# A change to a kernel

A Trainium2 kernel in raw Bass. Each change is traced through the code before it is run; then its result is given, and at the end why.

## The inputs

From the reference program:

~~~python
kernel_name = 'mk_adaln_d2_jaxref_r8_c8bb19'
~~~

The reference program's inputs, by name, type and shape:

~~~text
L0_attn_x: float32 [8, 512, 128]
L0_attn_w_qkv: float32 [128, 384]
L0_attn_w_proj: float32 [128, 128]
L0_attn_b_proj: float32 [128]
L0_ffn_gate_w: float32 [8, 128]
L0_ffn_expert_gate: float32 [8, 352, 128]
L0_ffn_expert_up: float32 [8, 352, 128]
L0_ffn_expert_down: float32 [8, 128, 352]
L0_ffn_shared_gate: float32 [352, 128]
L0_ffn_shared_up: float32 [352, 128]
L0_ffn_shared_down: float32 [128, 352]
L0_c: float32 [8, 128]
L0_wmod: float32 [128, 768]
L1_attn_w_qkv: float32 [128, 384]
L1_attn_w_proj: float32 [128, 128]
L1_attn_q_gamma: float32 [8]
L1_attn_q_beta: float32 [8]
L1_attn_k_gamma: float32 [8]
L1_attn_k_beta: float32 [8]
L1_ffn_wqkv: float32 [2, 128, 1536]
L1_ffn_q_scale: float32 [2, 64]
L1_ffn_k_scale: float32 [2, 64]
L1_ffn_wo: float32 [2, 512, 128]
L1_ffn_ln_g: float32 [2, 128]
L1_ffn_ln_b: float32 [2, 128]
L1_ffn_w1: float32 [2, 128, 682]
L1_ffn_b1: float32 [2, 682]
L1_ffn_w2: float32 [2, 341, 128]
L1_ffn_b2: float32 [2, 128]
L1_c: float32 [8, 128]
L1_wmod: float32 [128, 768]
~~~

## The kernel

This version passes the check below. Parts that the changes do not touch are left out, as marked.

~~~python
import numpy as np
import concourse.bass as bass
from concourse import mybir
from contextlib import ExitStack
F32 = mybir.dt.float32
BF16 = mybir.dt.bfloat16
U32 = mybir.dt.uint32
ALU = mybir.AluOpType
ACT = mybir.ActivationFunctionType
AX = mybir.AxisListType
B, S, C = 8, 512, 128
SLOTS = 2
NT = S // 128
H, DH = 16, 8
GRP = 4
NG = H // GRP
E, HID = 8, 352
CH = [128, 128, 96]
LH, LD, WIN = 8, 64, 64
DEPTH = 2
GH = 341
GC = [128, 128, 85]
# ... lines 23 to 27 left out
RING = 8
TURN = (2, 3, 0, 1)
def columns(sizes):
    at, out = 0, {}
    for name, n in sizes:
# ... lines 33 to 51 stand in the diff
MC, NM_ = columns(MOE_SIZES)
# ... lines 53 to 55 left out
def constants():
    t = {}
    t["ident"] = np.eye(128)
    t["center"] = np.eye(128) - 1.0 / 128
    blk = np.kron(np.ones((DH, DH)), np.eye(H)) / DH
# ... lines 61 to 67 stand in the diff
    t["sel4"] = sel
    t["iota8"] = np.tile(np.arange(E), (128, 1))
    f4 = np.float32
    tok = np.arange(S, dtype=f4)
    inv = (f4(1.0) / f4(10000.0) ** (np.arange(0, DH, 2, dtype=f4) / f4(DH))).astype(f4)
    fr = tok[None, :] * inv[:, None]
    cos, sin = np.cos(fr), np.sin(fr)
# ... lines 75 to 77 left out
    inv = (f4(1.0) / f4(10000.0) ** (half / f4(LD))).astype(f4)
    fr = tok[None, :] * inv[:, None]
# ... lines 80 to 104 stand in the diff
    i, j = np.arange(128)[:, None], np.arange(192)[None, :] - 64
    out[:, SC["mask"][0]:SC["mask"][1]] = np.where((i < j) | (i > j + WIN), MASKED, 0.0)
    return out
def schedule(only_head):
# ... lines 109 to 127 left out
    moe.update({10: [("g", 1)], 13: [("c", 1)], 29: [("lc", 2, 0)], 30: [("ls", 2, 0)], 31: [("lb", 2, 0)],
                32: [("p", 1, 0, 0), ("p", 1, 0, 1), ("hs", 0)], 33: [("v", 1, 0)], 34: [("hr", 0)],
                35: [("hb", 0, 0), ("hb", 0, 1)]})
# ... lines 131 to 151 stand in the diff
    end = [("o", 0), f[0], head[0], f[1], head[1], f[2], head[2], f[3], head[3], f[4], f[5], *head[4:6], f[6],
# ... lines 153 to 182 left out
    where, count, turn, k, both = {}, [0, 0], 0, 0, True
    before = {}
    for step in order:
        if step[0] == "s":
            continue
        if step[0] in ("one bank", "two banks"):
# ... lines 189 to 197 left out
def adaln_kernel(nc, x, consts, sel, ones, att_w, moe_w, ffn_w, vec, cT, wmod, out):
    ctx = ExitStack()
    with ctx:
        def sb(name, shape, dt=F32):
            return ctx.enter_context(nc.sbuf_tensor(name, shape, dt))
        sems = []
        def sem(name):
            s = ctx.enter_context(nc.semaphore(name))
            sems.append(s)
            return s
        banks = ctx.enter_context(nc.psum_tensor("banks", [128, 8, 512], F32))
        bank = [banks[:, i, :] for i in range(8)]
# ... lines 210 to 218 left out
        def K(n):
            return cst[:, CC[n][0]:CC[n][1]]
# ... lines 221 to 224 left out
        def FW(n, d):
            return fw[:, FC[f"{n}{d}"][0]:FC[f"{n}{d}"][1]]
        def V_(n):
            return vc[:, VC[n][0]:VC[n][1]]
        def MOD(l, j, u):
            return modu[:, 7 * l + j, u:u + 1]
        def SEL(n):
            return selb[:, SC[n][0]:SC[n][1]]
        ident = K("ident")
        identb = SEL("ident")
        mask2 = SEL("mask").unsqueeze(1).to_broadcast([128, 2, 192])
        X = [sb(f"X{u}", [128, S]) for u in range(SLOTS)]
        Hh = [sb(f"H{u}", [128, S]) for u in range(SLOTS)]
        G = [sb(f"G{u}", [128, S]) for u in range(SLOTS)]
        SH = [sb(f"SH{u}", [128, S]) for u in range(SLOTS)]
        XC = [sb(f"XC{u}", [128, S]) for u in range(SLOTS)]
        SQ = [sb(f"SQ{u}", [128, S]) for u in range(SLOTS)]
        ve = sb("ve", [128, SLOTS, NT])
# ... lines 243 to 248 stand in the diff
        def part(n):
            a = cur[0]
            cur[0] += n
            assert cur[0] <= ARENA, cur[0]
            return ar[:, a:a + n]
# ... lines 254 to 284 left out
        lg, top, topf, comb, c2, w2v = (small(n) for n in (E, 8, 8, E, E, 2))
        topi = [a.bitcast(U32) for a in small(8)]
        s4 = [a.rearrange("p t e -> p (t e)") for a in small(1)]
        cur[0] = 0
# ... lines 289 to 295 stand in the diff
        pr = [p.rearrange("p (a j k) -> p a j k", a=2, j=2) for p in prf]
# ... lines 297 to 306 stand in the diff
        rows = [XC[u][:, :].bitcast(BF16)[:, 0:S] for u in range(SLOTS)]
        mx = [sb(f"mx{i}", [128, 16]) for i in range(2)]
# ... lines 309 to 311 left out
        lm = [sb(f"lm{i}", [128, 2, 2]) for i in range(3)]
# ... lines 313 to 325 left out
        with nc.Block() as block:
# ... lines 327 to 343 left out
            def _(pe):
# ... lines 345 to 352 left out
                    nc.tensor.matmul(bank[1][:, i * 128:(i + 1) * 128], AW(n), K("center8"),
                                     start=True, stop=True).then_inc(s_pe0, 1)
            @block.vector
            def _(dve):
                done = [0]
                def step(ins):
                    done[0] += 1
                    ins.then_inc(s_dve0, 1)
# ... lines 361 to 366 stand in the diff
                                           bank[0][:, 0:12 * B].rearrange("p (l j b) -> p l j b", l=2, j=6)))
                for j in (1, 4):
                    step(nc.vector.tensor_scalar(m[:, :, j, :], m[:, :, j, :], 1.0, None, ALU.add))
                for j in (2, 5):
# ... lines 371 to 375 left out
                    step(nc.vector.tensor_scalar(a, a, 0.25, None, ALU.max))
# ... lines 377 to 383 stand in the diff
        ln_rstd = sem("ln_rstd"); ln_h = sem("ln_h")
        at_sq = sem("at_sq"); at_sd = sem("at_sd")
        at_rs = sem("at_rs")
        sp_hi = sem("sp_hi"); sp_r = sem("sp_r"); sp_pool = sem("sp_pool"); sp_mid = sem("sp_mid"); sp_done = sem("sp_done")
        vaug_one = sem("vaug_one")
        st_wr = [sem(f"st_wr{u}") for u in range(SLOTS)]
        st_rd = [sem(f"st_rd{i}") for i in range(RING)]
        ones_rd = sem("ones_rd")
        a_mm = sem("a_mm"); a_mx = sem("a_mx"); m_spl = sem("m_spl"); m_row = sem("m_row")
        s_mm = sem("s_mm"); e_done = sem("e_done"); pv_done = sem("pv_done"); o_raw = sem("o_raw"); o_clear = sem("o_clear")
        den_rec = sem("den_rec")
        x_att = sem("x_att")
        gt_exp = sem("gt_exp"); gt_comb = sem("gt_comb")
        cb_wr = sem("cb_wr")
# ... lines 398 to 407 stand in the diff
        x_last = sem("x_last"); o_dma = sem("o_dma")
# ... lines 409 to 418 left out
        NW = SLOTS * NT * 2
# ... lines 420 to 425 stand in the diff
        def a_count(l, n, s):
            return l * NU * 16 + (n - 2 * l) * 16 + s
        def program(turn, only_head):
            start, att_steps, moe_steps, lp_steps, lw_steps, end_steps, STEP, bank6_steps = schedule(only_head)
            def read(engine, *name):
                _, b, n = STEP[name]
                engine.wait_ge(step_read[b], n + 1)
# ... lines 433 to 440 left out
            with nc.Block() as block:
# ... lines 442 to 522 left out
                def _(pe):
                    mm = nc.tensor.matmul
                    def to_rows(dst, u, k):
                        src = stp[u][:, :, :, :].rearrange("p t j k -> p (t j k)")
                        d = dst[0:3 * k, :].bitcast(BF16)
                        for t in range(NT):
                            r = nc.tensor.transpose(d[:, t * 128:(t + 1) * 128], src[:, t * 3 * k:(t + 1) * 3 * k], identb)
                        return r
# ... lines 531 to 537 left out
                    def step(kind, *a):
                        if kind == "s":
                            return
                        _, b, n = STEP[(kind, *a)]
# ... lines 542 to 548 stand in the diff
                            for t in range(NT):
                                r = nc.tensor.transpose(o[:, cols(t)], xin[u][:, 0, t, :], ident)
# ... lines 551 to 618 left out
                        elif kind == "g":
                            pe.wait_ge(ln_h, ln_n(1, u) + 1)
                            for t in range(NT):
                                r = mm(o[:, t * E:(t + 1) * E], Hh[u][:, cols(t)], MW("gate"), start=True, stop=True)
                        elif kind == "c":
# ... lines 624 to 636 stand in the diff
                                r = mm(o[:, :], FW("wo", a[0])[:, f * 128:(f + 1) * 128], qk[u][:, f, :],
                                       start=(f == 0), stop=(f == 3))
                        elif kind in ("fg", "fa"):
                            d, _, c = a
# ... lines 641 to 721 left out
                    def moe():
# ... lines 723 to 732 left out
                        for m, (u, e, c) in enumerate(units):
# ... lines 734 to 750 left out
                            for st in early(moe_steps.get(m, []), 2):
# ... lines 752 to 757 stand in the diff
                                pe.wait_ge(e_done, 2 * NU * 16)
                            if d and u == 0:
                                pe.wait_ge(l_ex, 4 * d * NW)
# ... lines 761 to 798 stand in the diff
                                o = bank[2 * (w % 2) + par][:, 0:384].rearrange("p (j k) -> p j k", j=2)
                                mm(o[:, :, lo:192], identb, mask2[:, :, lo:192], start=True, stop=False)
# ... lines 801 to 808 left out
                        def transposes(w):
                            t = w // 2 % 4
                            pe.wait_ge(l_p, d * NW + w + 1)
# ... lines 812 to 819 stand in the diff
                                    r = nc.tensor.transpose(bank[4][:, a:a + 128], pr[w % 3][:, par, j, 128:256], ident)
# ... lines 821 to 823 left out
                        def values(w):
                            u, t, hq = w // 8, w // 2 % 4, w % 2
# ... lines 826 to 830 left out
                            for j in range(2):
                                for first in ((True, False) if t else (True,)):
                                    for par in range(2):
# ... lines 834 to 838 left out
                                        else:
                                            r = mm(o[:, 0:64], vv[u][:, t - 1, h * LD:(h + 1) * LD],
# ... lines 841 to 849 stand in the diff
                            if w:
# ... lines 851 to 853 left out
                            transposes(w)
# ... lines 855 to 869 stand in the diff
                        attention(1)
                        for d in range(DEPTH):
                            local_layer(d)
                        pe.wait_ge(l_o, DEPTH * NW // 2)
# ... lines 874 to 876 left out
                def _(act):
                    fn = nc.scalar.activation
                    def step(kind, *a):
                        if kind == "s":
                            return split(*a)
                        k, b, _ = STEP[(kind, *a)]
# ... lines 883 to 891 left out
                        elif kind == "p" and a[0] == 1:
                            _, u, i = a
                            act.wait_ge(step_mm, k + 1)
                            fn((SQ[u], G[u])[i][:, :], o[:, :], ACT.Square).then_inc(at_sq, 1)
                            fn((qf, kf)[i][u], o[:, :], ACT.Copy).then_inc(step_read[b], 1)
                        elif kind == "v":
                            act.wait_ge(step_mm, k + 1)
                            act.wait_ge(vaug_one, at_n(a[0], u) + 1)
                            fn(vaug[u][:, :, :, 0:DH].rearrange("p t h c -> p (t h) c"),
                               o[:, :].rearrange("p (a c) -> p a c", c=DH), ACT.Copy).then_inc(step_read[b], 1)
# ... lines 902 to 908 stand in the diff
                        elif kind == "hb" and a[1] == 1:
                            split(1, a[0])
                        elif kind == "y":
                            act.wait_ge(step_mm, k + 1)
                            fn(XC[u][:, :], o[:, :], ACT.Identity, scale=MOD(a[0], 2, u), bias=MOD(a[0], 6, u)) \
                                .then_inc(step_read[b], 1)
# ... lines 915 to 920 left out
                        elif kind == "fg":
                            d, u, c = a
                            act.wait_ge(step_mm, k + 1)
                            fn(gated[u][c][0:GC[c], :], o[0:GC[c], :], ACT.Identity,
                               bias=V_(f"b1{d}")[0:GC[c], 3 + c:4 + c]).then_inc(step_read[b], 1)
# ... lines 926 to 957 left out
                    def evacuate(l, n):
                        u, g = divmod(n, NG)
                        act.wait_ge(pv_done, (l * NU + n + 1) * NT)
                        fn(raw[u][g], bank[5][:, :], ACT.Copy).then_inc(o_raw, 1)
                    def moe():
                        for m in range(SLOTS * (E + 1) * 3):
# ... lines 964 to 967 left out
                            fn(sl[u][m % 2][0:c, :], bank[2 * (m % 2)][0:c, :], ACT.Silu).then_inc(mo_sl, 1)
# ... lines 969 to 994 stand in the diff
                            if w >= 2:
                                act.wait_ge(l_pv, d * NW + w - 1)
                            if t:
                                fn(ptp[w % 2][:, 0:256].rearrange("p (h q) -> p h q", h=4),
                                   bank[5][:, :].rearrange("p (h q) -> p h q", h=4)[:, :, 0:64], ACT.Copy).then_inc(l_evp, 1)
                            fn(ptc[w % 2], bank[4][:, :], ACT.Copy).then_inc(l_ev, 1)
                        def output(w):
                            u, t = w // 8, w // 2 % 4
                            act.wait_ge(l_pv, d * NW + w + 1)
                            fn(qk[u][:, 0:4, t * 128:(t + 1) * 128],
                               bank[6][:, :].rearrange("p (f t) -> p f t", f=4), ACT.Copy).then_inc(l_o, 1)
                        for w in range(NW):
                            u, t, hq = w // 8, w // 2 % 4, w % 2
# ... lines 1008 to 1010 left out
# ... lines 1011 to 1020 stand in the diff
# ... lines 1021 to 1039 left out
                def _(dve):
                    tt, ts, stt = nc.vector.tensor_tensor, nc.vector.tensor_scalar, nc.vector.scalar_tensor_tensor
                    links = [0]
                    def link(ins):
                        links[0] += 1
                        ins.then_inc(dve_link, 1)
                        dve.wait_ge(dve_link, links[0])
                    def three_parts(u, k, done):
                        src = st128[:, u, 0:NT * k].rearrange("p (t k) -> p t k", t=NT)
                        r = strem[:, u, 0:NT * k].rearrange("p (t k) -> p t k", t=NT)
                        q = stp[u][:, :, :, :].rearrange("p t j k -> p (t j k)")[:, 0:NT * 3 * k] \
                            .rearrange("p (t j k) -> p t j k", t=NT, j=3)
                        link(nc.vector.tensor_copy(q[:, :, 0, :], src))
                        link(tt(r, src, q[:, :, 0, :], ALU.subtract))
                        link(nc.vector.tensor_copy(q[:, :, 1, :], r))
                        tt(q[:, :, 2, :], r, q[:, :, 1, :], ALU.subtract).then_inc(done, 1)
# ... lines 1056 to 1066 left out
                    def step(kind, *a):
# ... lines 1068 to 1145 left out
                        elif kind == "g":
# ... lines 1147 to 1166 left out
                            for j, dst in enumerate((comb[u], c2[u])):
# ... lines 1168 to 1177 stand in the diff
                            read(dve, kind, *a)
                            shift(u)
                        elif kind == "fa":
                            d, u, c = a
                            dve.wait_ge(step_mm, k + 1)
                            dve.wait_ge(w1_gl, (d * SLOTS + u) * 3 + c + 1)
                            stt(gated[u][c][0:GC[c], :], o[0:GC[c], :], V_(f"b1{d}")[0:GC[c], c:c + 1],
                                gated[u][c][0:GC[c], :], ALU.add, ALU.mult).then_inc(step_read[b], 1)
# ... lines 1186 to 1249 left out
                    def local_layer(d):
# ... lines 1251 to 1302 stand in the diff
                            lo = 64 if t else 128
                            dve.wait_ge(l_ex, 4 * (d * NW + w + 1))
                            link(nc.vector.reciprocal(lrec[w % 3][:, :, :], lsum[w % 3][:, :, :]))
                            for par in range(2):
                                for j in range(2):
# ... lines 1308 to 1316 stand in the diff
                            if w + 2 < NW:
                                maxima(w + 2)
                            for st in lw_steps[d].get((w - 1, 1), []):
# ... lines 1320 to 1327 stand in the diff
                        nc.vector.tensor_copy(modu[:, :, u:u + 1].rearrange("p k o -> p o k"),
# ... lines 1329 to 1343 left out
                def _(pool):
                    tt = nc.gpsimd.tensor_tensor
# ... lines 1346 to 1355 stand in the diff
                        nc.gpsimd.memset(vaug[u][:, :, :, DH:DH + 1], 1.0).then_inc(vaug_one, 1)
                    def scaled(m):
# ... lines 1358 to 1361 left out
                        tt(hx[u][e % 2], Hh[u][:, :], cb[m % 4], ALU.mult).then_inc(hx_ready, 1)
# ... lines 1363 to 1398 left out
                    norm_step(3, 0)
# ... lines 1400 to 1416 stand in the diff
            nc.gpsimd.sem_clear(range(first, last + 1))
# ... lines 1418 to 1421 left out
def lay_out(v):
# ... lines 1423 to 1427 left out
    def swapped(w, width):
        return np.roll(w.reshape(w.shape[0], -1, width), width // 2, axis=2).reshape(w.shape)
# ... lines 1430 to 1447 left out
    w = np.concatenate([f["L0_ffn_shared_down"][None], f["L0_ffn_expert_down"]]).transpose(2, 0, 1)
# ... lines 1449 to 1468 stand in the diff
        vec[f"b2{d}"] = col(f["L1_ffn_b2"][d])
    vec["bproj"] = col(f["L0_attn_b_proj"])
    for n, src in (("qg", "q_gamma"), ("qb", "q_beta"), ("kg", "k_gamma"), ("kb", "k_beta")):
        vec[n] = col(np.repeat(f["L1_attn_" + src], H))
    ffn_w = np.concatenate([ffn[n] for n, _ in FFN_SIZES], axis=1)
    vec = np.concatenate([vec[n] for n, _ in VEC_SIZES], axis=1)
    cT = np.concatenate([f["L0_c"].T, f["L1_c"].T], axis=1)
    wmod = np.stack([f["L0_wmod"], f["L1_wmod"]])
    ones = np.full((3, RING * S), 0x3F803F80, np.uint32).view(np.float32)
    return {"x": pad(f["L0_attn_x"], B + SLOTS), "consts": constants(), "sel": selectors(), "ones": ones, "att_w": att_w, "moe_w": moe_w,
            "ffn_w": ffn_w, "vec": vec, "cT": cT, "wmod": wmod}
def kernel(**inputs):
# ... lines 1481 to 1484 left out
    for name, a in lay_out(inputs).items():
        a = np.ascontiguousarray(a)
        arrays[f"in_{name}"] = a
        args.append(nc.dram_tensor(f"in_{name}", a.shape, mybir.dt.from_np(a.dtype), kind="ExternalInput").ap())
    args.append(nc.dram_tensor("out", (B, S, C), F32, kind="ExternalOutput").ap())
    adaln_kernel(nc, *args)
    return run_bass_kernel_spmd(nc, [arrays], core_ids=[0]).results[0]["out"]
~~~

## The check

Each version is built for the chip and then run in the instruction-level simulator with its race detector on. The run must end, and the outputs must be finite and agree with the reference within bounds. A version can fail by a data race, a semaphore race, a deadlock, NaN or inf, wrong values, a read of memory that it has not written, or a refusal by the build. The simulator fills memory that was never written with NaN and refuses most reads of bytes that still belong to an earlier tile.

## Change 1, to the kernel above

~~~diff
--- before.py
+++ after.py
@@ -33,19 +33,19 @@
         out[name] = (at, at + n)
         at += n
     return out, at
-CONST_SIZES = [("ident", 128), ("center", 128), ("center8", 128), ("inv", 1), ("blk16", H), ("blk2", 2),
-               ("sel4", GRP), ("iota8", E), ("cos", S), ("sin", S), ("xa", S), ("xb", S), ("xai", S),
-               ("xbi", S)]
-SEL_SIZES = [("o", NG * 128), ("h", 2 * 128), ("n", 4 * 128), ("ident", 128), ("mask", 192)]
+CONST_SIZES = [("ident", 128), ("center", 128), ("center8", 128), ("inv", 1), ("blk16", H),
+               ("sel4", GRP), ("iota8", E), ("cos", S), ("sin", S), ("xa", NT * LD),
+               ("xb", NT * LD), ("xai", NT * LD), ("xbi", NT * LD)]
+SEL_SIZES = [("o", NG * 128), ("h", 2 * 128), ("ident", 128), ("mask", 192)]
 ATT_SIZES = [("q0", 128), ("qr0", 128), ("k0", 128), ("kr0", 128), ("v0", 128), ("qT1", 128),
              ("kT1", 128), ("v1", 128), ("p0", NG * 128), ("p1", NG * 128)]
 MOE_SIZES = [("gate", E), ("g", (E + 1) * HID), ("u", (E + 1) * HID), ("d", (E + 1) * 3 * 128)]
 QKV = 4 * 128
-FFN_ONE = [("q", QKV), ("qr", QKV), ("k", QKV), ("kr", QKV), ("v", QKV), ("wo", 4 * 128),
+FFN_ONE = [("q", QKV), ("k", QKV), ("v", QKV), ("wo", 4 * 128),
            ("w1", 2 * GH), ("w2", 3 * 128)]
 VEC_SIZES = [("bproj", 1), ("qg", 1), ("qb", 1), ("kg", 1), ("kb", 1)] + [
     (f"{n}{d}", w) for d in range(DEPTH)
-    for n, w in (("qs", 1), ("qsr", 1), ("ks", 1), ("ksr", 1), ("lg", 1), ("lb", 1), ("b1", 6), ("b2", 1))]
+    for n, w in (("qs", LD), ("qsr", LD), ("ks", LD), ("ksr", LD), ("lg", 1), ("lb", 1), ("b1", 6), ("b2", 1))]
 FFN_SIZES = [(f"{n}{d}", w) for d in range(DEPTH) for n, w in FFN_ONE]
 CC, NC_ = columns(CONST_SIZES)
 AC, NA_ = columns(ATT_SIZES)
@@ -61,7 +61,6 @@
     t["center8"] = np.eye(128) - blk
     t["inv"] = np.full((128, 1), 1.0 / 128)
     t["blk16"] = np.tile(np.eye(H), (DH, 1)) / DH
-    t["blk2"] = np.kron(np.eye(2), np.ones((LD, 1)))
     sel = np.zeros((128, GRP))
     for j in range(GRP):
         sel[32 * j + DH, j] = 1.0
@@ -80,25 +79,22 @@
     base = (half + f4(0.4 * LD)) / f4(1.4 * LD)
     scale = base[:, None] ** ((tok - S // 2) / f4(WIN // 2))[None, :]
     cos, sin = np.cos(fr), np.sin(fr)
-    two = lambda a, b: np.tile(np.concatenate([a, b]), (2, 1))
+    two = lambda a, b: np.concatenate([a, b]).reshape(LD, NT, 128).transpose(2, 1, 0).reshape(128, NT * LD)
     t["xa"] = two(8 * cos * scale, 8 * cos * scale)
     t["xb"] = two(-8 * sin * scale, 8 * sin * scale)
     t["xai"] = two(cos / scale, cos / scale)
     t["xbi"] = two(-sin / scale, sin / scale)
     return np.concatenate([t[n].astype(np.float32) for n, _ in CONST_SIZES], axis=1)
 def selectors():
-    o, h, n = np.zeros((3, H, NG, GRP, 32)), np.zeros((3, 2 * H, 2, DH, H)), np.zeros((3, 16, 4, 2, LD))
+    o, h = np.zeros((3, H, NG, GRP, 32)), np.zeros((3, 2 * H, 2, DH, H))
     for g in range(NG):
         for k in range(GRP):
             o[:, GRP * g + k, g, k] = 1.0
     for k in range(2):
         for head in range(H):
             h[:, k * H + head, k, :, head] = 1.0
-    for f in range(4):
-        for k in range(2):
-            n[:, (4 + f) * 2 + k, f, k] = 1.0
     out = np.zeros((128, NS_), np.float32)
-    for name, a in (("o", o), ("h", h), ("n", n)):
+    for name, a in (("o", o), ("h", h)):
         a = a.reshape(a.shape[0] * a.shape[1], -1)
         out[:a.shape[0], SC[name][0]:SC[name][1]] = a
     out[:, SC["ident"][0]:SC["ident"][1]] = np.eye(128)
@@ -131,21 +127,15 @@
     for k in range(32):
         moe.setdefault(41 + k // 3, []).append(("a", 1, k // 16, k % 16))
     moe[53] = [("m", 1, 0)]
-    def norms(d, u):
-        return [("nr", d, u)] + [("nb", d, u, f) for f in range(4)]
     def feed_forward(d, u):
         return [("wo", d, u)] + [(k, 4 + d, u) for k in ("lc", "ls", "lb")] + \
             [(k, d, u, c) for k in ("fg", "fa") for c in range(3)] + [("f2", d, u)]
     lp = [[{}, {}], [{}, {}]]
     lp[0][0] = dict(enumerate(way_out(1, 1)))
-    for d in range(DEPTH):
-        n = norms(d, 0)
-        lp[d][1] = {3: n[0:1], 4: n[1:3], 6: n[3:5]}
     f = feed_forward(0, 1)
     lp[1][0] = {0: f[0:1], 1: f[1:2], 2: f[2:3], 3: f[3:4], 4: f[4:6], 5: f[6:7], 6: f[7:9], 7: f[9:11]}
     lw = [{}, {}]
     for d in range(DEPTH):
-        lw[d].update(zip(((2, 1), (3, 0), (3, 1), (4, 0), (4, 1)), ([st] for st in norms(d, 1))))
         lw[d].update(zip(((9, 1), (10, 0), (10, 1), (11, 0), (11, 1), (12, 0), (12, 1), (13, 0), (13, 1), (14, 0),
                           (14, 1)), ([st] for st in feed_forward(d, 0))))
     f = feed_forward(1, 1)
@@ -243,6 +233,8 @@
         rs = sb("rs", [128, SLOTS, NT])
         mhalf = sb("mhalf", [128, NT])
         st128 = sb("st128", [128, SLOTS, 128])
+        nrm = sb("nrm", [128, SLOTS, 2, NT, LH])
+        tab = sb("tab", [128, DEPTH, 4, NT, LD])
         ARENA = 20480
         ar = sb("stage_memory", [128, ARENA])
         cur = [0]
@@ -289,7 +281,7 @@
         qk = [part(8 * S).rearrange("p (i t) -> p i t", i=8) for u in range(SLOTS)]
         vv = [part(NT * S).rearrange("p (t f) -> p t f", t=NT) for u in range(SLOTS)]
         pr_at = cur[0]
-        qs = [part(S) for _ in range(2)]
+        raw2 = [part(S) for _ in range(2)]
         sqr = [part(S) for _ in range(2)]
         cur[0] = pr_at
         prf = [part(4 * 256) for _ in range(3)]
@@ -297,10 +289,9 @@
         prz = [p.rearrange("p (b k) -> p b k", b=4)[:, :, 0:64] for p in prf]
         ptc = [part(512) for _ in range(2)]
         xt = [part(S) for _ in range(2)]
-        tab = part(4 * S).rearrange("p (i t) -> p i t", i=4)
+        xs = [part(S) for _ in range(3)]
         ptp = [part(512) for _ in range(2)]
-        sqr.append(ptp[1])
-        gated = [[tab[:, c, :] for c in range(3)], [ptc[0], ptc[1], ptp[0]]]
+        gated = [xs, [ptc[0], ptc[1], ptp[0]]]
         cur[0] = 0
         stp = [sb(f"stp{u}", [128, NT, 3, 2 * H], BF16) for u in range(SLOTS)]
         strem = sb("strem", [128, SLOTS, 128])
@@ -361,6 +352,10 @@
                     dve.wait_ge(s_dve0, done[0])
                 dve.wait_ge(s_pe0, 14)
                 step(nc.vector.tensor_copy(selb[:, :], selt))
+                for d in range(DEPTH):
+                    for i, (t, n) in enumerate((("xa", "qs"), ("xb", "qsr"), ("xai", "ks"), ("xbi", "ksr"))):
+                        step(nc.vector.tensor_tensor(tab[:, d, i, :, :], K(t).rearrange("p (t e) -> p t e", t=NT),
+                                                     V_(f"{n}{d}").unsqueeze(1).to_broadcast([128, NT, LD]), ALU.mult))
                 step(nc.vector.tensor_copy(wqc[:, :, :], bank[1][:, 0:256].rearrange("p (i c) -> p i c", i=2)))
                 m = mod[:, :, 0:B].rearrange("p (l j) b -> p l j b", l=2)
                 step(nc.vector.tensor_copy(m[:, :, 0:6, :],
@@ -377,7 +372,7 @@
                     step(nc.vector.tensor_tensor(g, a, s, ALU.mult))
                 step(nc.vector.tensor_scalar(m[:, :, 6, :], m[:, :, 2, :], V_("bproj"), None, ALU.mult))
                 step(nc.vector.tensor_scalar(m[:, 1, 6, :], m[:, 1, 2, :], 0.0, None, ALU.mult))
-        x_in = [sem(f"x_in{u}") for u in range(SLOTS)]; step_mm = sem("step_mm"); step_read = [sem(f"step_read{i}") for i in range(2)]; f_r1 = sem("f_r1")
+        x_in = [sem(f"x_in{u}") for u in range(SLOTS)]; step_mm = sem("step_mm"); step_read = [sem(f"step_read{i}") for i in range(2)];
         mod_ready = sem("mod_ready")
         dve_link = sem("dve_link"); zeroed = sem("zeroed"); sp_first = sem("sp_first"); l_evp = sem("l_evp")
         ln_sq = sem("ln_sq")
@@ -398,10 +393,10 @@
         cb_rd = [sem(f"cb_rd{u}") for u in range(4)]
         hx_ready = sem("hx_ready"); mo_g = sem("mo_g"); mo_u = sem("mo_u"); mo_sl = sem("mo_sl")
         mo_hd = sem("mo_hd"); mo_dn = sem("mo_dn"); x_moe = sem("x_moe")
-        sh_ready = [sem(f"sh_ready{u}") for u in range(SLOTS)]; tb_ready = sem("tb_ready")
-        f_main = sem("f_main"); f_rot = sem("f_rot"); f_cp = sem("f_cp"); f_sq = sem("f_sq")
-        f_t1 = sem("f_t1"); f_t2 = sem("f_t2"); f_tt = sem("f_tt"); f_stat = sem("f_stat")
-        f_v = sem("f_v"); f_vc = sem("f_vc"); f_n2 = sem("f_n2"); f_sd = sem("f_sd"); f_rn = sem("f_rn")
+        sh_ready = [sem(f"sh_ready{u}") for u in range(SLOTS)]
+        f_main = sem("f_main"); f_cp = sem("f_cp"); f_sq = sem("f_sq"); f_ss = sem("f_ss")
+        f_cos = sem("f_cos"); f_sin = sem("f_sin"); f_tt = sem("f_tt"); f_rn = sem("f_rn")
+        f_tr = sem("f_tr"); f_ev = sem("f_ev"); f_v = sem("f_v"); f_vc = sem("f_vc")
         l_s = sem("l_s"); l_nm = sem("l_nm"); l_ex = sem("l_ex"); l_p = sem("l_p")
         l_tr = sem("l_tr"); l_ev = sem("l_ev"); l_pv = sem("l_pv"); l_o = sem("l_o")
         w1_gl = sem("w1_gl")
@@ -420,6 +415,10 @@
         def early(steps, k):
             n = 2 if steps and steps[0][0] == "a" else 0
             return steps[n:] if k == 2 else steps[k:k + 1] if n else []
+        def item(d, u, i):
+            return (d * SLOTS + u) * 8 + i
+        def tile_of(i):
+            return ("k", "q")[i // 4], i % 4
         def row_of(s):
             t, hh = divmod(s, GRP)
             return hh * NT + t
@@ -542,7 +541,7 @@
                         if n:
                             pe.wait_ge(step_read[b], n)
                         o = bank[6 + b]
-                        u = a[0] if kind in ("hb", "a", "m") else a[1] if kind in ("p", "db", "nb", "fg", "fa") else a[-1]
+                        u = a[0] if kind in ("hb", "a", "m") else a[1] if kind in ("p", "db", "fg", "fa") else a[-1]
                         cols = lambda t: slice(t * 128, (t + 1) * 128)
                         if kind == "x":
                             pe.wait_ge(x_in[u], 16)
@@ -624,13 +623,6 @@
                             pe.wait_ge(gt_comb, u + 1)
                             for t in range(NT):
                                 r = nc.tensor.transpose(o[0:E, cols(t)], comb[u][:, t, :], ident)
-                        elif kind == "nr":
-                            pe.wait_ge(f_rn, a[0] * SLOTS + u + 1)
-                            r = to_rows(o, u, 16)
-                        elif kind == "nb":
-                            read(pe, "nr", a[0], u)
-                            r = mm(o[:, :], SEL("n")[0:48, a[2] * 128:(a[2] + 1) * 128], rows[u][0:48, :],
-                                   start=True, stop=True)
                         elif kind == "wo":
                             pe.wait_ge(l_o, (a[0] * NW + (u + 1) * 8) // 2)
                             for f in range(4):
@@ -752,6 +744,15 @@
                                 step(*st)
                         down(53)
                     def local_layer(d):
+                        def turned(d, u, i):
+                            m = item(d, u, i)
+                            pe.wait_ge(f_tt, m + 1)
+                            if m % 16 >= 2:
+                                pe.wait_ge(f_ev, m - 1)
+                            for f in range(4):
+                                r = nc.tensor.transpose(bank[4 + m % 2][:, f * 128:(f + 1) * 128],
+                                                        xs[m % 3][:, f * 128:(f + 1) * 128], ident)
+                            r.then_inc(f_tr, 1)
                         for u in slots:
                             pe.wait_ge(sh_ready[u], 2 * d + 1)
                             if (d, u) == (0, 0):
@@ -761,38 +762,39 @@
                                 pe.wait_ge(l_ev, d * NW)
                                 pe.wait_ge(l_o, d * NW // 2)
                             for i in range(8):
-                                j = (d * SLOTS + u) * 8 + i
-                                n, f = ("q", "k")[i // 4], i % 4
-                                if u or i >= 2:
-                                    pe.wait_ge(f_cp, j - 1)
-                                    pe.wait_ge(f_t2, j - 1)
-                                for w, dst, s in ((n, bank[2 * (i % 2)], f_main), (n + "r", bank[2 * (i % 2) + 1], f_rot)):
-                                    mm(dst[:, :], FW(w, d)[:, f * 128:(f + 1) * 128], SH[u][:, :], start=True, stop=True) \
-                                        .then_inc(s, 1)
-                                if i >= 2:
-                                    norm_sums(d, u, i - 2)
+                                m = item(d, u, i)
+                                n, t = tile_of(i)
+                                if m % 16 >= 3:
+                                    pe.wait_ge(f_cp, m - 2)
+                                    pe.wait_ge(f_sq, m - 2)
+                                    pe.wait_ge(f_sin, m - 2)
+                                mm(bank[m % 16 % 3][:, :], SH[u][:, t * 128:(t + 1) * 128], FW(n, d),
+                                   start=True, stop=True).then_inc(f_main, 1)
                                 if i % 2:
                                     t = i // 2
                                     k = (d * SLOTS + u) * NT + t
                                     if u or t:
                                         pe.wait_ge(f_vc, k)
-                                    mm(bank[5][:, :], SH[u][:, t * 128:(t + 1) * 128], FW("v", d),
+                                    mm(bank[3][:, :], SH[u][:, t * 128:(t + 1) * 128], FW("v", d),
                                        start=True, stop=True).then_inc(f_v, 1)
                                 for st in lp_steps[d][u].get(i, []):
                                     step(*st)
+                                if i >= 2:
+                                    turned(d, u, i - 2)
                             if u == 0:
-                                norm_sums(d, u, 6)
-                                norm_sums(d, u, 7)
+                                turned(d, u, 6)
+                                turned(d, u, 7)
                         def scores(w):
                             u, t, hq = w // 8, w // 2 % 4, w % 2
                             lo = 0 if t else 64
-                            if w < 2:
-                                pe.wait_ge(f_cp, (d + 1) * SLOTS * 8 - 1 + w)
-                                pe.wait_ge(f_t2, (d + 1) * SLOTS * 8 - 1 + w)
+                            if w == 0:
+                                pe.wait_ge(f_cp, item(d, 1, 8))
+                                pe.wait_ge(f_sq, item(d, 1, 8))
+                                pe.wait_ge(f_sin, item(d, 1, 8))
+                            if w == 1:
+                                pe.wait_ge(f_vc, (d + 1) * SLOTS * NT)
                             if w % 8 == 0:
-                                pe.wait_ge(f_tt, (d * SLOTS + w // 8 + 1) * 8)
-                                for f in range(4):
-                                    read(pe, "nb", d, u, f)
+                                pe.wait_ge(f_ev, item(d, u, 8))
                             if w >= 2:
                                 pe.wait_ge(l_ex, 4 * (d * NW + w - 1))
                             for par in range(2):
@@ -812,8 +814,7 @@
                             if w:
                                 pe.wait_ge(l_ev, d * NW + w)
                             else:
-                                pe.wait_ge(f_n2, (d + 1) * SLOTS)
-                                pe.wait_ge(f_vc, (d + 1) * SLOTS * NT)
+                                pe.wait_ge(f_ev, item(d, 1, 8))
                             for par in range(2):
                                 for j in range(2):
                                     a = (2 * par + j) * 128
@@ -841,9 +842,9 @@
                                                    ptp[w % 2][:, a // 2:a // 2 + 64], start=False, stop=True)
                             r.then_inc(l_pv, 1)
                         scores(0)
-                        norm_sums(d, 1, 6)
+                        turned(d, 1, 6)
                         scores(1)
-                        norm_sums(d, 1, 7)
+                        turned(d, 1, 7)
                         for w in range(NW):
                             if w + 2 < NW:
                                 scores(w + 2)
@@ -855,15 +856,6 @@
                             for st in lw_steps[d].get((w, 1), []):
                                 step(*st)
                         values(NW - 1)
-                    def norm_sums(d, u, i):
-                        pe.wait_ge(f_sq, (d * SLOTS + u) * 8 + i + 1)
-                        if u and i == 0:
-                            pe.wait_ge(f_n2, d * SLOTS + 1)
-                        for t in range(NT):
-                            a = (t * 8 + i) * 2
-                            r = mm(bank[4][:, a:a + 2], sqr[i % 3][:, t * 128:(t + 1) * 128], K("blk2"),
-                                   start=True, stop=True)
-                        r.then_inc(f_stat, 1)
                     if not only_head:
                         attention(0)
                         moe()
@@ -902,7 +894,7 @@
                         elif kind == "hs":
                             read(act, "hs", u)
                             fn(st128[:, u, :], st128[:, u, :], ACT.Sqrt).then_inc(at_sd, 1)
-                        elif kind in ("hr", "dr", "nr"):
+                        elif kind in ("hr", "dr"):
                             n = 3 * H * (2 if kind == "hr" else 1)
                             act.wait_ge(step_mm, k + 1)
                             fn(rows[u][0:n, :], o[0:n, :].bitcast(BF16)[:, 0:S], ACT.Copy).then_inc(step_read[b], 1)
@@ -969,26 +961,32 @@
                             for st in moe_steps.get(m, []):
                                 step(*st)
                     def local_layer(d):
+                        def laid(u, i):
+                            m = item(d, u, i)
+                            n, t = tile_of(i)
+                            act.wait_ge(f_tr, m + 1)
+                            a = 4 * (n == "k")
+                            fn(qk[u][:, a:a + 4, t * 128:(t + 1) * 128],
+                               bank[4 + m % 2][:, :].rearrange("p (f t) -> p f t", f=4), ACT.Copy).then_inc(f_ev, 1)
                         for u in slots:
                             for i in range(8):
-                                j = (d * SLOTS + u) * 8 + i
-                                act.wait_ge(f_main, j + 1)
-                                if u or i >= 2:
-                                    act.wait_ge(f_t1, j - 1)
-                                fn(qs[i % 2], bank[2 * (i % 2)][:, :], ACT.Copy).then_inc(f_cp, 1)
-                                act.wait_ge(f_cp, j + 1)
-                                if u or i >= 3:
-                                    act.wait_ge(f_stat, j if i < 3 else j - 2)
-                                fn(sqr[i % 3], qs[i % 2], ACT.Square).then_inc(f_sq, 1)
+                                m = item(d, u, i)
+                                act.wait_ge(f_main, m + 1)
+                                if m % 16 >= 2:
+                                    act.wait_ge(f_cos, m - 1)
+                                    act.wait_ge(f_ss, m - 1)
+                                fn(raw2[m % 2], bank[m % 16 % 3][:, :], ACT.Copy).then_inc(f_cp, 1)
+                                fn(sqr[m % 2], bank[m % 16 % 3][:, :], ACT.Square).then_inc(f_sq, 1)
                                 if i % 2:
                                     t = i // 2
                                     act.wait_ge(f_v, (d * SLOTS + u) * NT + t + 1)
-                                    fn(vv[u][:, t, :], bank[5][:, :], ACT.Copy).then_inc(f_vc, 1)
-                                if u and i == 0:
-                                    act.wait_ge(f_n2, d * SLOTS + 1)
-                                    fn(st128[:, 0, 0:64], st128[:, 0, 0:64], ACT.Sqrt).then_inc(f_sd, 1)
+                                    fn(vv[u][:, t, :], bank[3][:, :], ACT.Copy).then_inc(f_vc, 1)
+                                if u or i >= 3:
+                                    laid(*divmod(8 * u + i - 3, 8))
                                 for st in lp_steps[d][u].get(i, []):
                                     step(*st)
+                        for i in range(5, 8):
+                            laid(1, i)
                         def transposed(w):
                             t = w // 2 % 4
                             act.wait_ge(l_tr, d * NW + w + 1)
@@ -1011,10 +1009,10 @@
                             act.wait_ge(l_nm, d * NW + w + 1)
                             for par in range(2):
                                 for j in range(2):
-                                    a = (t * 8 + 2 * hq + j) * 2 + par
+                                    h = 4 * hq + 2 * j + par
                                     fn(pr[w % 3][:, par, j, 64 + lo:256],
                                        bank[2 * (w % 2) + par][:, j * 192 + lo:j * 192 + 192], ACT.Exp,
-                                       scale=st128[:, u, a:a + 1], bias=lm[w % 3][:, par, j:j + 1],
+                                       scale=nrm[:, u, 1, t, h:h + 1], bias=lm[w % 3][:, par, j:j + 1],
                                        accum_out=lsum[w % 3][:, par, j:j + 1]).then_inc(l_ex, 1)
                             if w:
                                 transposed(w - 1)
@@ -1168,10 +1166,6 @@
                                 link(tt(dst, io, one(topf[u][:, :, j], E), ALU.is_equal))
                                 link(tt(dst, dst, one(w2v[u][:, :, j], E), ALU.mult))
                             tt(comb[u], comb[u], c2[u], ALU.add).then_inc(gt_comb, 1)
-                        elif kind == "nb":
-                            _, u, f = a
-                            dve.wait_ge(step_mm, k + 1)
-                            tt(qk[u][:, 4 + f, :], qk[u][:, 4 + f, :], o[:, :], ALU.mult).then_inc(step_read[b], 1)
                         elif kind == "wo":
                             dve.wait_ge(step_mm, k + 1)
                             tt(Hh[u][:, :], Hh[u][:, :], o[:, :], ALU.add).then_inc(step_read[b], 1)
@@ -1251,52 +1245,60 @@
                         if d == 0:
                             dve.wait_ge(ln_h, ln_n(3, 0) + 1)
                             shift(0)
-                        for i, (t, s) in enumerate((("xa", "qs"), ("xb", "qsr"), ("xai", "ks"), ("xbi", "ksr"))):
-                            ts(tab[:, i, :], K(t), V_(f"{s}{d}"), None, ALU.mult).then_inc(tb_ready, 1)
-                        dve.wait_ge(tb_ready, 4 * (d + 1))
+                        by_head = lambda a: a.rearrange("p (h e) -> p h e", h=LH)
+                        halves = lambda a: a.rearrange("p (h s e) -> p h s e", h=LH, s=2)
+                        def sines(u, i):
+                            m = item(d, u, i)
+                            n, t = tile_of(i)
+                            dve.wait_ge(f_main, m + 1)
+                            if m % 16 >= 3:
+                                dve.wait_ge(f_tr, m - 2)
+                            b = tab[:, d, 2 * (n == "k") + 1, t, :].rearrange("p (s e) -> p s e", s=2) \
+                                .unsqueeze(1).to_broadcast([128, LH, 2, LD // 2])
+                            tt(halves(xs[m % 3]), halves(bank[m % 16 % 3][:, :])[:, :, ::-1, :], b, ALU.mult).then_inc(f_sin, 1)
+                        def squared_norms(u, i):
+                            m = item(d, u, i)
+                            n, t = tile_of(i)
+                            dve.wait_ge(f_sq, m + 1)
+                            a = nrm[:, u, n == "q", t, :]
+                            link(nc.vector.tensor_reduce(a, by_head(sqr[m % 2]), axis=AX.X, op=ALU.add))
+                            ts(a, a, 1e-24, None, ALU.max).then_inc(f_ss, 1)
                         def rotated(u, i):
-                            j = (d * SLOTS + u) * 8 + i
-                            dve.wait_ge(f_rot, j + 1)
-                            tt(qk[u][:, i, :], bank[2 * (i % 2) + 1][:, :], tab[:, 2 * (i // 4) + 1, :], ALU.mult) \
-                                .then_inc(f_t2, 1)
-                        def squared_norms(u):
-                            dve.wait_ge(f_stat, (d * SLOTS + u + 1) * 8)
-                            ts(st128[:, u, 0:64], bank[4][:, 0:64], 1e-24, None, ALU.max).then_inc(f_n2, 1)
-                        def reciprocal_norms(u):
-                            if u == 0:
-                                dve.wait_ge(f_sd, d + 1)
-                                nc.vector.reciprocal(st128[:, u, 0:64], st128[:, u, 0:64]).then_inc(f_r1, 1)
-                            dve.wait_ge(f_r1, d * SLOTS + u + 1)
-                            three_parts(u, 16, f_rn)
+                            m = item(d, u, i)
+                            n, t = tile_of(i)
+                            dve.wait_ge(f_cos, m + 1)
+                            dve.wait_ge(f_sin, m + 1)
+                            if n == "q":
+                                tt(xs[m % 3], xs[m % 3], xt[m % 2], ALU.add).then_inc(f_tt, 1)
+                            else:
+                                link(tt(xs[m % 3], xs[m % 3], xt[m % 2], ALU.add))
+                                dve.wait_ge(f_rn, m + 1)
+                                tt(by_head(xs[m % 3]), by_head(xs[m % 3]),
+                                   nrm[:, u, 0, t, :].unsqueeze(2).to_broadcast([128, LH, LD]), ALU.mult).then_inc(f_tt, 1)
                         for u in slots:
-                            rotated(u, 0)
                             for i in range(8):
-                                j = (d * SLOTS + u) * 8 + i
-                                if i < 7:
-                                    rotated(u, i + 1)
-                                dve.wait_ge(f_t1, j + 1)
-                                dve.wait_ge(f_t2, j + 1)
-                                tt(qk[u][:, i, :], qk[u][:, i, :], xt[i % 2], ALU.add).then_inc(f_tt, 1)
-                                if u and i == 1:
-                                    reciprocal_norms(0)
+                                sines(u, i)
+                                squared_norms(u, i)
+                                if u or i:
+                                    rotated(*divmod(8 * u + i - 1, 8))
                                 for st in lp_steps[d][u].get(i, []):
                                     step(*st)
-                            if u == 0:
-                                squared_norms(0)
                             if d == 0 and u == 0:
                                 dve.wait_ge(ln_h, ln_n(3, 1) + 1)
                                 shift(1)
+                        rotated(1, 7)
                         def maxima(w):
                             u, t, hq = w // 8, w // 2 % 4, w % 2
                             lo = 0 if t else 64
-                            a = (t * 8 + 2 * hq) * 2
                             dve.wait_ge(l_s, d * NW + w + 1)
+                            if w % 8 == 0:
+                                dve.wait_ge(f_rn, item(d, u, 8))
                             if w < 3:
                                 nc.vector.memset(prz[w], 0.0)
                             s = banks[:, 2 * (w % 2):2 * (w % 2) + 2, 0:384].rearrange("p b (j k) -> p b j k", j=2)
                             link(nc.vector.tensor_reduce(lm[w % 3][:, :, :], s[:, :, :, lo:192], axis=AX.X, op=ALU.max))
                             stt(lm[w % 3][:, :, :], lm[w % 3][:, :, :], -1.0,
-                                st128[:, u, a:a + 4].rearrange("p (j b) -> p b j", b=2), ALU.mult, ALU.mult) \
+                                nrm[:, u, 1, t, 4 * hq:4 * hq + 4].rearrange("p (j b) -> p b j", b=2), ALU.mult, ALU.mult) \
                                 .then_inc(l_nm, 1)
                         def normalise(w):
                             t = w // 2 % 4
@@ -1308,9 +1310,7 @@
                                     p = pr[w % 3][:, par, j, lo:256]
                                     r = ts(p, p, lrec[w % 3][:, par, j:j + 1], None, ALU.mult)
                             r.then_inc(l_p, 1)
-                        dve.wait_ge(f_sq, (d + 1) * SLOTS * 8)
                         maxima(0)
-                        squared_norms(1)
                         maxima(1)
                         for w in range(NW):
                             normalise(w)
@@ -1320,8 +1320,6 @@
                                 step(*st)
                             for st in lw_steps[d].get((w, 0), []):
                                 step(*st)
-                            if w == 2:
-                                reciprocal_norms(1)
                         for st in lw_steps[d].get((NW - 1, 1), []):
                             step(*st)
                     def modulation(u, ahead):
@@ -1346,10 +1344,22 @@
                     def norm_step(i, u):
                         read(pool, "ls", i, u)
                         tt(rs[:, u, :], ve[:, u, :], mhalf[:, :], ALU.pow).then_inc(ln_rstd, 1)
-                    def reciprocal_norms(d, u):
-                        pool.wait_ge(f_n2, d * SLOTS + u + 1)
-                        n = st128[:, u, 0:64]
-                        tt(n, n, mhalf[:, 0:1].to_broadcast([128, 64]), ALU.pow).then_inc(f_r1, 1)
+                    def cosines(d, u, i):
+                        m = item(d, u, i)
+                        n, t = tile_of(i)
+                        pool.wait_ge(f_cp, m + 1)
+                        if m % 16 >= 2:
+                            pool.wait_ge(f_tt, m - 1)
+                        heads = lambda a: a.rearrange("p (h e) -> p h e", h=LH)
+                        tt(heads(xt[m % 2]), heads(raw2[m % 2]),
+                           tab[:, d, 2 * (n == "k"), t, :].unsqueeze(1).to_broadcast([128, LH, LD]), ALU.mult) \
+                            .then_inc(f_cos, 1)
+                    def reciprocal_norms(d, u, i):
+                        m = item(d, u, i)
+                        n, t = tile_of(i)
+                        pool.wait_ge(f_ss, m + 1)
+                        a = nrm[:, u, n == "q", t, :]
+                        tt(a, a, mhalf[:, 0:1].to_broadcast([128, LH]), ALU.pow).then_inc(f_rn, 1)
                     def value_tile(l, u):
                         nc.gpsimd.memset(vaug[u], 0.0).then_inc(zeroed, 1)
                         pool.wait_ge(zeroed, at_n(l, u) + 1)
@@ -1400,17 +1410,14 @@
                     for d in range(DEPTH):
                         for u in slots:
                             for i in range(8):
-                                j = (d * SLOTS + u) * 8 + i
-                                pool.wait_ge(tb_ready, 4 * (d + 1))
-                                pool.wait_ge(f_cp, j + 1)
-                                if u or i >= 2:
-                                    pool.wait_ge(f_tt, j - 1)
-                                tt(xt[i % 2], qs[i % 2], tab[:, 2 * (i // 4), :], ALU.mult).then_inc(f_t1, 1)
+                                cosines(d, u, i)
+                                if u or i:
+                                    reciprocal_norms(d, *divmod(8 * u + i - 1, 8))
                                 if d == 0 and u == 0 and i == 6:
                                     norm_step(3, 1)
                                 if d == 1 and u == 0 and i == 2:
                                     norm_step(4, 1)
-                        reciprocal_norms(d, 1)
+                        reciprocal_norms(d, 1, 7)
                         norm_step(4 + d, 0)
                     norm_step(5, 1)
                     head()
@@ -1449,20 +1456,18 @@
     moe["d"] = pad(w, 384).reshape(3, 128, E + 1, C).transpose(1, 2, 0, 3).reshape(128, -1)
     moe_w = np.concatenate([moe[n] for n, _ in MOE_SIZES], axis=1)
     ffn, vec = {}, {}
-    twice = lambda a: np.concatenate([a, a])
     col = lambda a: a.reshape(-1, 1)
     for d in range(DEPTH):
         w = f["L1_ffn_wqkv"][d]
         q, k, ffn[f"v{d}"] = w[:, :QKV], w[:, QKV:2 * QKV], w[:, 2 * QKV:]
-        ffn[f"q{d}"], ffn[f"qr{d}"] = q, swapped(q, LD)
-        ffn[f"k{d}"], ffn[f"kr{d}"] = k, swapped(k, LD)
+        ffn[f"q{d}"], ffn[f"k{d}"] = q, k
         ffn[f"wo{d}"] = f["L1_ffn_wo"][d].reshape(4, 128, C).transpose(1, 0, 2).reshape(128, -1)
         ffn[f"w1{d}"] = f["L1_ffn_w1"][d]
         ffn[f"w2{d}"] = pad(f["L1_ffn_w2"][d], 384).reshape(3, 128, C).transpose(1, 0, 2).reshape(128, -1)
         for n, src in (("qs", "q_scale"), ("ks", "k_scale")):
             a = f["L1_ffn_" + src][d]
-            vec[f"{n}{d}"] = col(twice(a))
-            vec[f"{n}r{d}"] = col(twice(np.roll(a, LD // 2)))
+            vec[f"{n}{d}"] = np.tile(a, (128, 1))
+            vec[f"{n}r{d}"] = np.tile(np.roll(a, LD // 2), (128, 1))
         vec[f"lg{d}"], vec[f"lb{d}"] = col(f["L1_ffn_ln_g"][d]), col(f["L1_ffn_ln_b"][d])
         b1 = f["L1_ffn_b1"][d]
         vec[f"b1{d}"] = np.concatenate([pad(b1[k * GH:(k + 1) * GH], 384).reshape(3, 128) for k in range(2)]).T
~~~

### Trace

1. The diff, in order.
 - Column tables: `qr`/`kr`, `blk2` and selector `n` go. `xa`..`xbi` become token-major, 256 wide. `qs`..`ksr` become 64 wide.
 - Schedule: the `nr`/`nb` steps leave `lp` and `lw`.
 - Memory: `nrm` and `tab` are new. In the arena, `raw2` replaces `qs`, `xs` (3 parts) replaces `tab`, and `sqr` has 2 parts. `gated[0]` is now `xs`.
 - Setup: eight products fill `tab`.
 - Semaphores: `f_rot`, `f_t1`, `f_t2`, `f_stat`, `f_n2`, `f_sd`, `f_r1`, `tb_ready` go. `f_ss`, `f_cos`, `f_sin`, `f_tr`, `f_ev` come.
 - PE: projections into banks 0-2, v into bank 3, `turned` transposes into banks 4/5.
 - ACT: Copy and Square from the bank, and `laid` into `qk`.
 - DVE: `sines`, `squared_norms`, `rotated`. Pool: `cosines`, `reciprocal_norms`.
 - Host layout: the tables follow.

2. Space. Added: `nrm` 128 + `tab` 2048 + vectors 504 floats. Removed: constants 2 + 4*256 = 1026 floats, and FFN weights 2*2*512 = 2048 floats. The arena loses one 512 part. The net is a decrease, so space is no concern.

3. Is the new layout right in values? `two` gives (64,512) -> (64,4,128) -> (128,4,64), which matches `"p (t e) -> p t e"`. The swapped half comes from `[:, :, ::-1, :]`, with scale `np.roll(a, 32)` and sign in `xb`. In `laid`, `a = 4*(n=="k")` puts q in 0:4 and k in 4:8. The Exp scale head `4*hq+2*j+par` equals the (j b) order in `maxima`. The values agree.

4. Operand rules. `sines` has one PSUM input, one SBUF input, three free dimensions ([64,8],[-32,2],[1,32]), and an SBUF output. Pool's `cosines` and `reciprocal_norms` touch only `xt`, `raw2`, `tab`, `nrm` and `mhalf`, all SBUF. Nothing illegal is visible. `nrm[:, u, n == "q", t, :]` indexes with a bool, which acts as 0 or 1 if the builder takes it as an int.

5. Arena overlaps. `raw2` lies on `prf[0]` and `sqr` on `prf[1]`. `maxima(0)` memsets `prz[0]`; could Pool still read `raw2`? `rotated(1, 7)` waits `f_cos` for item 15 first, which closes it. `gated[0]` = `xs`: ACT's `fg` waits `step_mm`, from a PE matmul issued after all transposes, and matmuls complete in order. At d=1 the DVE has already handled `f2` before it writes `xs` again.

6. Bank reuse. PE writes bank `m % 16 % 3` after `f_cp`, `f_sq`, `f_sin` >= m-2, so item m-3 has been read. For d=1, items 16..18 are covered by `pe.wait_ge(l_ex, 4 * d * NW)`. `turned` waits `f_ev` >= m-1, so item m-2 has left bank 4+m%2. Writes against reads are ordered.

7. Do ACT and DVE read one bank together? ACT Copy/Square of item m and DVE `sines` of item m both wait only `f_main` >= m+1. The Trainium skill's PSUM page says that ScalarE-read with VectorE-read in one bank × quadrant raises `PSUM_COLLISION`. Nothing orders these two reads. This is a real hazard on the chip; whether the check flags read against read is not shown. It stays open as a possible B.

8. Progress, first trips, d=0 u=0.
 - PE i=0,1: `f_main` 1, 2, and v. ACT: `f_cp` and `f_sq` 1, 2.
 - DVE: `sines(0)`, `squared_norms(0)`, `sines(1)`, `squared_norms(1)`, then `rotated(0)`, which needs `f_cos` 1 and `f_rn` 1. Pool gives both: cosines 0, cosines 1, reciprocal 0.
 - PE i=2: main, `f_main` 3, then `turned(0)`, `f_tt` >= 1: met.
 - ACT i=3: `laid(0)` needs `f_tr` 1: met. DVE `sines(3)` needs `f_main` 4 and `f_tr` 1: PE i=3 needs only item 0 reads, so it is met.

9. Middle, i=5. PE issues main 5 after item 2 is read, then `turned(3)` waits `f_tt` >= 4. DVE gives that in `rotated(3)` at its i=4, which needs `f_main` 5 (already issued) and `f_rn` 4. Pool gives that after cosines 4 (`f_cp` 5, `f_tt` >= 3). Progress holds.

10. Last trips of u=0. PE i=7: main 7, `f_main` = 8, then `turned(5)` with `f_tt` >= 6. DVE i=7: `sines(7)`, `squared_norms(7)`, `rotated(6)`, so `f_tt` = 7. The loop always rotates one item behind (`rotated(*divmod(8 * u + i - 1, 8))`). So at the end of u=0 item 7 is not rotated.

11. What does PE do next? Still in u=0:
 `if u == 0: turned(d, u, 6); turned(d, u, 7)`.
 `turned(0, 0, 6)` needs `f_tt` >= 7: met. `turned(0, 0, 7)` runs `pe.wait_ge(f_tt, m + 1)` with m=7, so it needs `f_tt` >= 8. Only `rotated(0, 7)` supplies the eighth increment.

12. Where is `rotated(0, 7)`? In DVE's u=1, i=0 trip, where `8*1+0-1 = 7`. That trip starts with `sines(1, 0)`, m=8: `dve.wait_ge(f_main, m + 1)`, which needs `f_main` >= 9. The ninth `f_main` comes from PE's main for u=1, i=0, which stands after `turned(0, 0, 7)` in PE's stream.
 - PE waits `f_tt` >= 8 with the count at 7.
 - DVE waits `f_main` >= 9 with the count at 8.

13. Can another line break the cycle? `f_tt` is incremented only in `rotated`, once per item in either branch. `f_main` is incremented only by the projection matmul. The DVE code between the u trips, `if d == 0 and u == 0:`, only waits `ln_h` and shifts. The call `rotated(1, 7)` after the loop is item 15. Each engine takes its waits in stream order, so neither can skip ahead. The cycle is closed.

14. Correction check on the off-by-one: is `f_tt` 8 perhaps reached from steps? The `lp_steps` increment `step_read` and others, not `f_tt`. The counts in step 10 stand. ACT's `laid` for item 5 at u=1, i=0 comes after `f_main` 9 too, so it stalls as well. Pool waits for `f_cp` 9.

15. Weighing. Layout, space, operands and arena reuse hold. The paired ACT/DVE bank reads are a possible conflict, dependent on what the check reports. The PE/DVE cycle between `turned(0, 0, 7)` and `sines(1, 0)` in the first local layer is certain on every schedule. The forecast is that the run stops there with both engines waiting on each other.

Verdict before the run: it deadlocks (chance of passing: 3 in 100).

### Result

The version failed with a data race.

~~~text
PsumBankConflict: PSUM bank conflict (core 0): Activation READ(banks) and the earlier DVE READ(banks) both use PSUM bank 0, partitions 0-31, and nothing orders them: the earlier instruction is DVE instruction #551 and engine Activation is only synchronized with DVE instructions through #550.
Prior Instruction I-6919 : DVE TensorTensor wait:S[f_main]>=1 out=[dt.float32@stage_memory_set+17408:[[20480, 128], [1, 512]]] in=[dt.float32@banks_set+32:[[4096, 128], [64, 8], [-32, 2], [1, 32]], dt.float32@tab_set+768:[[2048, 128], [0, 8], [1, 64]]] op=AluOpType.mult  update:S[f_sin]++1
Current Instruction I-5075 : ACT Activation wait:S[f_main]>=1 out=[dt.float32@stage_memory_set+12288:[[20480, 128], [1, 512]]] in=[dt.float32@banks_set:[[4096, 128], [1, 512]], 0, 1, 0] func=ActivationFunctionType.Copy  update:S[f_cp]++1
~~~

## Trying a fix

Step 7 found this: on bank 0, ACT's Copy I-5075 and DVE's `sines` product I-6919 (DVE #551, ACT synchronized through #550) wait only `f_main` >= 1. Square shares the fault. Steps 11 to 13 found a second, the PE/DVE cycle at item 7; both are mended.

~~~diff
--- before.py
+++ after.py
@@ -780,9 +780,6 @@
                                 for st in lp_steps[d][u].get(i, []):
                                     step(*st)
-                                if i >= 2:
-                                    turned(d, u, i - 2)
-                            if u == 0:
-                                turned(d, u, 6)
-                                turned(d, u, 7)
+                                if u or i >= 2:
+                                    turned(d, *divmod(8 * u + i - 2, 8))
                         def scores(w):
                             u, t, hq = w // 8, w // 2 % 4, w % 2
@@ -1252,4 +1249,5 @@
                             n, t = tile_of(i)
                             dve.wait_ge(f_main, m + 1)
+                            dve.wait_ge(f_sq, m + 1)
                             if m % 16 >= 3:
                                 dve.wait_ge(f_tr, m - 2)
~~~

ACT finishes Copy and Square of an item before `sines` reads its bank. `squared_norms` already needs that `f_sq` count in the same trip, and neither the item's projection nor ACT's Copy and Square of it waits for its `f_sin`, so no new cycle arises. Items 6 and 7 are now transposed in trips 0 and 1 of slot 1, after projections 8 and 9, so `rotated(0, 7)` can run first. The counts of `f_tr` and `f_ev` keep their order. The risk left is a fault in the left-out schedule or steps. Chance of passing: 83 in 100.

The patched version passed the check.

The run confirms both hunks together; neither was tested alone, and the patched version was not run on a chip. The patch cures the fault: `sines` reads its bank only once ACT's Copy and Square have finished with it. It gives up the overlap of the DVE read with those two. By the printed lines the opposite order would also do, with ACT waiting for `f_sin` >= m + 1 before its Copy; that order was not run. The new projections and layout stay.

## Why change 1 failed

The deciding rule stands in the Trainium skill's PSUM page and agrees with the message: two engines on one bank × quadrant collide even when both only read. On trn2 this gives `PSUM_COLLISION`, and colliding readers mostly get wrong data. A chip would be harmed whenever the two reads overlap, and the shared `f_main` wait invites that.

The kernel before the change kept the readers apart: ACT read `bank[2 * (i % 2)]`, and DVE read the rotated product in `bank[2 * (i % 2) + 1]`. Dropping the `qr`/`kr` projections put both on one bank.

For the second fault the rule is that engines take their waits in stream order, so a wait must not stand in front of the instruction that its supplier needs first. Before the change `norm_sums(d, u, 7)` waited only for ACT's `f_sq`, which did not depend on a projection of the next slot.

The trace in hindsight. Step 7 found the exact pair, then left it open because "whether the check flags read against read is not shown". The check as printed names data races and a race detector but no PSUM bank conflict, so that remark was true of its text. The PSUM page cited there includes reads against reads, and the missing order was plain from the code, so the pair deserved more weight than a possible conflict. Its words "wait only `f_main`" hold for items 0 and 1 of each layer. From `m % 16 >= 2` ACT also waits for `f_cos` and `f_ss`, and from `m % 16 >= 3` DVE also waits for `f_tr`, but these count earlier items and do not order the pair.

Step 15 then ranked the deadlock above it. The conflict sits at item 0, while the cycle needs `turned(0, 0, 7)`, after `f_main` has reached 8. The conflict comes first.

The cycle of steps 11 to 13 recounts correctly, but no run showed it, since the check stopped earlier. The patched version does not have it: `turned(d, *divmod(8 * u + i - 2, 8))` moves items 6 and 7 behind the first two projections of u=1.

Step 2 also counts a saving from the arena, but `ARENA` stays 20480; the net decrease stands without it.

To carry over. When a change makes two engines read one PSUM bank in the same 32-partition quadrant, where they used to read separate banks, check that something orders the two reads, since read against read collides. Rank that against any deadlock by the first item at which each is met.
